# A change to a kernel

A Trainium2 kernel in raw Bass. Each change is traced through the code before it is run; then its result is given, and at the end why.

## The inputs

The reference program's inputs, by name, type and shape:

~~~text
x: float32 [4, 128, 64, 64]
L0_conv_dw_w: float32 [128, 1, 3, 3]
L0_conv_dw_b: float32 [128]
L0_conv_scale: float32 [1]
L0_conv_ln1_g: float32 [64]
L0_conv_ln1_b: float32 [64]
L0_conv_in_proj_w: float32 [256, 64]
L0_conv_conv_w: float32 [128, 1, 3, 3]
L0_conv_conv_b: float32 [128]
L0_conv_x_proj_w: float32 [4, 36, 128]
L0_conv_dt_w: float32 [4, 128, 4]
L0_conv_dt_b: float32 [4, 128]
L0_conv_A_logs: float32 [512, 16]
L0_conv_Ds: float32 [512]
L0_conv_out_norm_g: float32 [128]
L0_conv_out_norm_b: float32 [128]
L0_conv_out_proj_w: float32 [64, 128]
L0_conv_in_gamma: float32 [128]
L0_conv_in_beta: float32 [128]
L1_conv_ln0_g: float32 [128]
L1_conv_ln0_b: float32 [128]
L1_conv_ln1_g: float32 [128]
L1_conv_ln1_b: float32 [128]
L1_conv_ln2_g: float32 [128]
L1_conv_ln2_b: float32 [128]
L1_conv_W_out: float32 [128, 128]
L1_conv_W_whiten: float32 [128, 128]
L1_conv_W_key: float32 [512, 128]
L1_conv_W_recep: float32 [128, 128]
L1_conv_W_value: float32 [128, 512]
L2_conv_w_off: float32 [18, 64, 3, 3]
L2_conv_b_off: float32 [18]
L2_conv_w_def: float32 [64, 64, 3, 3]
L2_conv_b_def: float32 [64]
L2_conv_w_qkv: float32 [128, 64, 1, 1]
L2_conv_b_qkv: float32 [128]
L3_conv_kernel_td: float32 [128, 1, 9, 128]
L3_conv_kernel_dt: float32 [128, 1, 9, 128]
L3_conv_kernel_lr: float32 [128, 1, 9, 128]
L3_conv_kernel_rl: float32 [128, 1, 9, 128]
~~~

## The kernel

This version passes the check below. Parts that the changes do not touch are left out, as marked.

~~~python
from contextlib import ExitStack
import numpy as np
import concourse.bass as bass
from concourse import mybir
F32 = mybir.dt.float32
BF16 = mybir.dt.bfloat16
I32 = mybir.dt.int32
U32 = mybir.dt.uint32
ALU = mybir.AluOpType
ACT = mybir.ActivationFunctionType
AX_X = mybir.AxisListType.X
C = 128
B = 4
H = W = 64
L = H * W
BANK = 512
NCH = L // BANK
ROWS = BANK // W
QUARTERS = 4
HP = H + 2
class Stage:
    FIRST = 110
    def __init__(self, nc, name, sems, first=FIRST):
        self.nc, self.first, self.count, self.held = nc, first, len(sems), ExitStack()
# ... lines 25 to 28 left out
    def end(self):
        self.nc.all_engine_barrier(sems_to_clear=range(self.first, self.first + self.count))
        self.held.close()
class LayerNorm:
    def __init__(self, st, banks, first, src, square, rstd, out, centre, avg, gain, bias, eps, name="", depth=2):
        self.st, self.banks, self.first, self.name, self.depth = st, banks, first, name, depth
        self.src, self.sq, self.rstd, self.out = src, square, rstd, out
        self.centre, self.avg, self.gain, self.bias, self.eps = centre, avg, gain, bias, eps
# ... lines 37 to 60 left out
        act.activation(self.part(self.rstd, i), self.var(i), ACT.Ln, bias=self.eps).then_inc(self.sem("logged"), 1)
# ... lines 62 to 121 left out
def layer0(nc, A, x_in, x_out):
    D = C // 2
    N = 16
    T = 1024
    PIECES = L // T
    DIRS = 4
# ... lines 128 to 133 left out
    with ExitStack() as ctx:
        def sb(name, shape, dt=F32):
            return ctx.enter_context(nc.sbuf_tensor("s0_" + name, shape, dt))
        ident = sb("ident", [C, C])
# ... lines 138 to 153 left out
        ds = sb("ds", [C, DIRS])
# ... lines 155 to 173 left out
        banks = ctx.enter_context(nc.psum_tensor("p0_banks", [C, 8, BANK], F32))
# ... lines 175 to 182 left out
        def vec(i):
            return vecs[:, i:i + 1]
# ... lines 185 to 193 left out
        def piece(i):
            return slice(i * BANK, (i + 1) * BANK)
# ... lines 196 to 198 left out
        st = Stage(nc, "l0w", ["loaded", "prep", "comb"])
# ... lines 200 to 206 left out
            def _(sp):
                for dst, src in loads:
                    full = tuple(slice(None) for _ in dst.shape)
                    sp.dma_start(dst[full], src[full]).then_inc(st["loaded"], 16)
                sp.wait_ge(st["loaded"], 16 * len(loads))
            @block.scalar
            def _(act):
                act.wait_ge(st["loaded"], 16 * len(loads))
                act.activation(a_neg[:, :], a_log[:, :], ACT.Exp).then_inc(st["prep"], 1)
            @block.tensor
            def _(pe):
                pe.wait_ge(st["loaded"], 16 * len(loads))
                for k in range(DIRS):
                    last = pe.matmul(banks[:, 0, k * C:(k + 1) * C], xdt[:, k, :], dtw[:, k, :],
                                     start=True, stop=True)
                last.then_inc(st["comb"], 1)
# ... lines 223 to 245 left out
                def _(sp):
                    load_quarters(sp, st, u, x_in, b)
                    sp.wait_ge(st["normed"], NCH)
                    sp.dma_start(normed[:, :], ut[D:C, :]).then_inc(st["ln_stored"], 16)
                    sp.wait_ge(st["ln_stored"], 16)
                @block.gpsimd
                def _(pool):
                    pool.memset(g_pad[:, 0, :], 0.0)
                    pool.memset(g_pad[:, HP - 1, :], 0.0)
                    pool.memset(g_pad[:, 1:1 + H, 0:1], 0.0)
                    pool.memset(g_pad[:, 1:1 + H, HP - 1:HP], 0.0).then_inc(st["border"], 1)
# ... lines 257 to 309 left out
        def bc_rows_of(g, part):
            k, at = pieces[g]
            c = at // T
            group = k % 2 * 2 + c // 2
            first = (group * 3 + part) * C + c % 2 * D + k // 2 * 2 * N
            return bc_parts[first:first + 2 * N, :]
        def row_of(g, n):
            k, at = pieces[g]
# ... lines 318 to 320 left out
        def branch_stage(br):
# ... lines 322 to 335 left out
            with nc.Block() as block:
# ... lines 337 to 349 left out
                def _(pool):
                    pool.tensor_copy(out_cur[:, :], out_w[:, bass.ds(br, 1), :].rearrange("p a c -> p (a c)"))
                @block.vector
                def _(dve):
                    def rest(q):
                        dve.wait_ge(st["hi"], q + 1)
                        if q >= 2:
                            dve.wait_ge(st["lo"], q - 1)
                        dve.tensor_tensor(hs[:, q % 2, :], cs[:, q % 2, :], hi_mid[:, q % 2, 0, :], ALU.subtract)\
                           .then_inc(st["rest"], 1)
                    def low(q):
                        dve.wait_ge(st["mid"], q + 1)
                        if q >= 2:
                            dve.wait_ge(stored[q % 2][2], 16 * (q // 2))
                        dve.tensor_tensor(split[:, q % 2, :], hs[:, q % 2, :], hi_mid[:, q % 2, 1, :],
                                          ALU.subtract).then_inc(st["lo"], 1)
# ... lines 366 to 395 left out
                def _(pe):
                    def group(q):
# ... lines 398 to 402 left out
                        for j in range(2):
                            for c in range(2):
                                at = (2 * (q % 2) + c) * T + j * BANK
# ... lines 406 to 431 left out
                def _(act):
# ... lines 433 to 443 left out
                    def hi(q):
                        act.wait_ge(st["kept"], q + 1)
                        if q >= 2:
                            act.wait_ge(stored[q % 2][0], 16 * (q // 2))
                        act.activation(hi_mid[:, q % 2, 0, :], cs[:, q % 2, :], ACT.Copy).then_inc(st["hi"], 1)
# ... lines 449 to 454 left out
                    def mid(q):
                        act.wait_ge(st["rest"], q + 1)
                        if q >= 2:
                            act.wait_ge(stored[q % 2][1], 16 * (q // 2))
                        act.activation(hi_mid[:, q % 2, 1, :], hs[:, q % 2, :], ACT.Copy).then_inc(st["mid"], 1)
# ... lines 460 to 480 left out
        def scan_stage():
# ... lines 482 to 497 left out
            AHEAD = 3
# ... lines 499 to 513 left out
            def src(g, lo=0, n=T):
                k, at = pieces[g]
# ... lines 516 to 520 left out
            with nc.Block() as block:
                @block.sync
                def _(sp):
                    def load_b(s):
                        at = pool_until[s] - 1
# ... lines 526 to 596 left out
                def _(act):
# ... lines 598 to 626 left out
                    def carry_on(s):
                        end = 0 if pieces[s // N][0] >= 2 else T - 1
# ... lines 629 to 654 left out
                def _(dve):
# ... lines 656 to 659 left out
                    def times_b(s):
                        g, n, at = s // N, s % N, dve_until[s] - 1
# ... lines 662 to 668 left out
                    def keep_y(g):
                        k, at = pieces[g]
# ... lines 671 to 681 left out
                    for s in range(S):
# ... lines 683 to 695 left out
                        first = g % PIECES == 0
# ... lines 697 to 706 left out
                def _(pool):
# ... lines 708 to 711 left out
                    def times_b(s):
                        g = s // N
                        at = pool_until[s] - 1
# ... lines 715 to 736 left out
        def output_stage():
# ... lines 738 to 740 left out
            with nc.Block() as block:
                @block.sync
                def _(sp):
                    sp.dma_start(ut[0:D, :], normed[:, :]).then_inc(st["ln_loaded"], 16)
                    sp.wait_ge(st["ln_loaded"], 16)
                @block.vector
                def _(dve):
                    rows, cols = y_row.rearrange("p (h w) -> p h w", w=W), y_col.rearrange("p (w h) -> p h w", h=H)
# ... lines 749 to 763 left out
                def _(act):
                    act.preload_act_table_set(TABLES)
                    for i in range(NCH + 1):
                        if i < NCH:
                            norm.act_square(act, i)
                        if i >= 1:
                            norm.act_rstd(act, i - 1)
# ... lines 771 to 785 left out
        def finish_stage(b):
            st = Stage(nc, "l0e", LOAD_SEMS + ["dve", "logged", "std", "scaled", "leaky", "sum", "stored"])
            with nc.Block() as block:
                @block.sync
                def _(sp):
                    load_quarters(sp, st, u, x_in, b)
                    for q in range(QUARTERS):
                        sp.wait_ge(st["sum"], q + 1)
                        sp.dma_start(x_out[bass.ts(b, C), quarter(q)], u[:, quarter(q)]).then_inc(st["stored"], 16)
                    sp.wait_ge(st["stored"], 16 * QUARTERS)
                @block.scalar
                def _(act):
                    act.preload_act_table_set(TABLES)
                    act.wait_ge(st["dve"], 2)
                    act.activation(mv[:, 5:6], mv[:, 1:2], ACT.Ln, bias=eps[:, :]).then_inc(st["logged"], 1)
# ... lines 801 to 803 left out
                    for q in range(QUARTERS):
                        act.activation(xd[:, quarter(q)], xd[:, quarter(q)], ACT.Identity, scale=mv[:, 7:8],
                                       bias=mv[:, 4:5]).then_inc(st["scaled"], 1)
# ... lines 807 to 836 left out
def layer1(nc, A, x_in, x_out):
    HB = 4
    with ExitStack() as ctx:
        def sb(name, shape, dt=F32):
            return ctx.enter_context(nc.sbuf_tensor("s1_" + name, shape, dt))
# ... lines 842 to 863 left out
        banks = ctx.enter_context(nc.psum_tensor("p1_banks", [C, 8, BANK], F32))
        def vec(i):
            return vecs[:, i:i + 1]
        def piece(i):
            return slice(i * BANK, (i + 1) * BANK)
        st = Stage(nc, "l1w", ["loaded", "comb"])
# ... lines 870 to 872 left out
        with nc.Block() as block:
            @block.sync
            def _(sp):
                for dst, src in loads:
                    full = tuple(slice(None) for _ in dst.shape)
                    sp.dma_start(dst[full], src[full]).then_inc(st["loaded"], 16)
                sp.wait_ge(st["loaded"], 16 * len(loads))
            @block.tensor
            def _(pe):
                pe.wait_ge(st["loaded"], 16 * len(loads))
                pe.matmul(banks[:, 0, :], w_whiten[:, :], w_key[:, :], start=True, stop=True)
                pe.matmul(banks[:, 1, 0:C], w_whiten[:, :], w_recep[:, :], start=True, stop=True)\
                  .then_inc(st["comb"], 1)
            @block.vector
            def _(dve):
                dve.memset(eps[:, :], 1e-5)
                dve.wait_ge(st["comb"], 1)
                dve.tensor_copy(key_comb[:, :], banks[:, 0, :])
                dve.tensor_copy(recep_comb[:, :], banks[:, 1, 0:C])
        st.end()
        class Sigmoid:
# ... lines 894 to 897 left out
            def act_abs(self, act, i):
                act.activation(sig[:, piece(i)], self.src(i), ACT.Abs).then_inc(self.st["abs_done"], 1)
# ... lines 900 to 903 left out
            def act_log_sum(self, act, i):
                act.wait_ge(self.st["exp_done"], i + 1)
                act.activation(sig[:, piece(i)], sig[:, piece(i)], ACT.Ln, bias=1.0).then_inc(self.st["log_done"], 1)
            def dve_logsig(self, dve, i):
                dve.wait_ge(self.st["log_done"], i + 1)
                dve.scalar_tensor_tensor(sig[:, piece(i)], self.src(i), 0.0, sig[:, piece(i)], ALU.min,
                                         ALU.subtract).then_inc(self.st["logsig"], 1)
            def act_exp(self, act, i):
                act.wait_ge(self.st["logsig"], i + 1)
                act.activation(sig[:, piece(i)], sig[:, piece(i)], ACT.Exp).then_inc(self.st["sig_done"], 1)
        def attend_stage(b):
            names = ("one_", "two_", "three_")
            st = Stage(nc, "l1a", GN_SEMS + [s for name in names for s in ln_sems(name)] + Sigmoid.SEMS
# ... lines 917 to 930 left out
                def _(sp):
                    load_quarters(sp, st, x, x_in, b)
# ... lines 933 to 990 left out
        def feed_stage(b):
# ... lines 992 to 994 left out
            with nc.Block() as block:
                @block.tensor
                def _(pe):
                    def values(i):
# ... lines 999 to 1004 left out
                        last.then_inc(st["value"], 1)
# ... lines 1006 to 1019 left out
                def _(act):
                    act.preload_act_table_set(TABLES)
                    for i in range(NCH + 1):
                        if i < NCH:
                            for j in range(HB):
                                act.wait_ge(st["key"], HB * i + j + 1)
                                if i >= 2:
                                    act.wait_ge(st["value"], i - 1)
# ... lines 1028 to 1035 left out
                def _(dve):
                    for i in range(NCH + 1):
# ... lines 1038 to 1043 left out
                        if i >= 1:
# ... lines 1045 to 1047 left out
                            dve.wait_ge(st["value"], k + 1)
# ... lines 1049 to 1051 left out
                            dve.tensor_tensor(t[:, p], t[:, p], sig[:, p], ALU.add).then_inc(st["summed"], 1)
                            dve.wait_ge(st["summed"], k + 1)
# ... lines 1054 to 1056 left out
                def _(sp):
                    for q in range(QUARTERS):
                        sp.wait_ge(st["out"], (q + 1) * NCH // QUARTERS)
                        sp.dma_start(x_out[bass.ts(b, C), quarter(q)], x[:, quarter(q)]).then_inc(st["stored"], 16)
                    sp.wait_ge(st["stored"], 16 * QUARTERS)
            st.end()
        with nc.Fori(0, B) as b:
            attend_stage(b)
            feed_stage(b)
def layer2(nc, A, x_in, x_out):
    D = C // 2
    HD = C // 4
    TAPS = 9
    PAIRS = (TAPS + 1) // 2
    TILES = L // C
# ... lines 1072 to 1077 stand in the diff
    table = nc.dram_tensor("corner_table", [ER * ER, 4 * D], F32).ap()
    with ExitStack() as ctx:
        def sb(name, shape, dt=F32):
            return ctx.enter_context(nc.sbuf_tensor("s2_" + name, shape, dt))
        ident = sb("ident", [C, C])
        gavg = sb("gavg", [C, C])
        w_off = sb("w_off", [C, 6, HD])
        w_def = sb("w_def", [C, PAIRS, D])
        w_q4 = sb("w_q4", [C, C])
        w_k4 = sb("w_k4", [C, C])
        w_z = sb("w_z", [C, C])
        w_v = sb("w_v", [C, HD])
        vecs = sb("vecs", [C, 4])
        b_v = sb("b_v", [C, HD])
        b_off = sb("b_off", [C, 2 * TAPS])
        grid = sb("grid", [C, TILES, 2 * TAPS])
        eps = sb("eps", [C, 1])
# ... lines 1095 to 1101 stand in the diff
        frac = sb("frac", [C, 2, TILES, 2 * TAPS])
# ... lines 1103 to 1117 stand in the diff
        max_part = sb("max_part", [TILES, 3, C], BF16)
        stats = sb("stats", [C, NCH * 6])
# ... lines 1120 to 1131 stand in the diff
                 (vecs, A["l2_vecs"]), (b_v, A["l2_b_v"]), (b_off, A["l2_b_off"]), (grid, A["l2_grid"])]
        with nc.Block() as block:
            @block.sync
            def _(sp):
                for dst, src in loads:
                    full = tuple(slice(None) for _ in dst.shape)
                    sp.dma_start(dst[full], src[full]).then_inc(st["loaded"], 16)
                sp.wait_ge(st["loaded"], 16 * len(loads))
            @block.vector
            def _(dve):
# ... lines 1142 to 1149 stand in the diff
                                  ALU.add)
        st.end()
        def norm_stage(b):
            st = Stage(nc, "l2a", GN_SEMS)
            gn_dve, gn_pe, gn_act = group_norm(st, out, g[:, :], stats, mv, banks[:, 7, :], gavg[:, :],
                                               eps[:, :])
            with nc.Block() as block:
                @block.sync
                def _(sp):
                    load_quarters(sp, st, out, x_in, b)
                @block.tensor
                def _(pe):
                    gn_pe(pe)
                @block.scalar
                def _(act):
                    act.preload_act_table_set(TABLES)
                    gn_act(act)
                    act.wait_ge(st["gn_done"], 1)
                    act.activation(pad2[D:C, 1:1 + H, 0:W], g[0:D, :].rearrange("p (h w) -> p h w", w=W), ACT.Copy)
                @block.vector
                def _(dve):
                    gn_dve(dve)
                    dve.wait_ge(st["gn_done"], 1)
                    dve.tensor_copy(pad2[0:D, 1:1 + H, 1:1 + W], g[0:D, :].rearrange("p (h w) -> p h w", w=W))
            st.end()
        def corner_stage():
# ... lines 1176 to 1179 left out
            with nc.Block() as block:
                @block.tensor
                def _(pe):
# ... lines 1183 to 1189 left out
                    for q in range(2):
                        for m in range(6):
                            dy, dx = m // 2, 2 * (m % 2)
                            for j in range(4):
                                row = (4 * q + j) * ROWS + dy
                                last = pe.matmul(banks[j * HD:(j + 1) * HD, q, :], w_off[:, m, :],
                                                 pad2[:, row:row + ROWS, dx:dx + W], start=(m == 0), stop=(m == 5))
                        last.then_inc(st["off_row"], 1)
                    for q in range(2):
                        pe.wait_ge(st["off_kept"], q + 1)
                        for c in range(4):
                            last = pe.matmul(banks[:, 4 + q, c * C:(c + 1) * C],
                                             off_rows[:, q * BANK + c * C:q * BANK + (c + 1) * C],
                                             ident[:, :], start=True, stop=True)
                    last.then_inc(st["offset"], 1)
                    for t in range(TILES):
                        last = pe.matmul(banks[:, 6 + t // OFF, (t % OFF) * HD:(t % OFF + 1) * HD],
# ... lines 1207 to 1217 stand in the diff
                        n = min(SH, (i + 1) * GROUP) - i * GROUP
                        act.wait_ge(st["row"], i + 1)
                        act.activation(rows[:, i * GROUP:i * GROUP + n, :].rearrange("p a b -> p (a b)"),
                                       banks[0:ER, 2 + i % 2, 0:n * C], ACT.Copy).then_inc(st["row_done"], 1)
                    for q in range(2):
                        act.wait_ge(st["off_row"], q + 1)
                        act.activation(off_rows[:, piece(q)], banks[:, q, :], ACT.Copy).then_inc(st["off_kept"], 1)
                    act.wait_ge(st["v_sum"], 2)
                    act.activation(v_t[:, :, HD:D], v_t[:, :, HD:D], ACT.Gelu).then_inc(st["v_done"], 1)
                    for i in range(NCH):
# ... lines 1228 to 1233 stand in the diff
                    sp.wait_ge(st["row_done"], ROW_BANKS)
                    sp.dma_start(t3[:, :, 0:C], rows[:, 0:ER, :]).then_inc(st["table_0"], 16)
                    sp.dma_start(t3[:, :, C:2 * C], rows[:, 1:SH, :]).then_inc(st["table_1"], 16)
                    sp.wait_ge(st["table_0"], 16)
                    sp.wait_ge(st["table_1"], 16)
                @block.vector
                def _(dve):
                    count = [0]
                    def done(instruction):
# ... lines 1243 to 1261 left out
                    pairs = low[:, :, :].rearrange("p t (k a) -> p (t k) a", a=2)
                    flat = index_f[:, :, :].rearrange("p t k -> p (t k)")
                    done(dve.scalar_tensor_tensor(flat, pairs[:, :, 0], float(ER), pairs[:, :, 1], ALU.mult, ALU.add))
                    done(dve.tensor_scalar(index[:, :], flat, float(ER + 1), None, ALU.add))
# ... lines 1266 to 1269 left out
                    done(last)
                    dve.wait_ge(st["v"], 1)
                    for h in range(2):
                        dve.tensor_tensor(v_t[:, h * OFF:(h + 1) * OFF, HD:D],
                                          banks[:, 6 + h, :].rearrange("p (t d) -> p t d", d=HD),
# ... lines 1275 to 1373 stand in the diff
                    for t in range(TILES):
                        for j in range(NCH):
                            if j == AHEAD and t + 1 < TILES:
# ... lines 1377 to 1383 stand in the diff
                    dve.wait_ge(st["m"], 1)
                    dve.tensor_scalar(neg_max[:, :], neg_max[:, :], -1.0, None, ALU.mult).then_inc(st["m"], 1)
                    dve.wait_ge(st["mt"], 1)
                    dve.tensor_copy(max_rows[:, :], banks[0:TILES, SCORE, 0:C]).then_inc(st["part"], 1)
                    for j in range(3):
                        dve.wait_ge(st["part"], 2 * j + 1)
                        dve.tensor_copy(max_part[:, j, :], max_rows[:, :]).then_inc(st["part"], 1)
                        if j < 2:
                            dve.wait_ge(st["part"], 2 * j + 2)
                            dve.tensor_tensor(max_rows[:, :], max_rows[:, :], max_part[:, j, :], ALU.subtract)\
                               .then_inc(st["part"], 1)
                @block.tensor
                def _(pe):
                    def convolve(t):
                        pe.wait_ge(st["copied"], t + 1)
                        if t % GROUP == 0 and t > 0:
                            pe.wait_ge(st["gelu"], t // GROUP)
                        for m in range(PAIRS):
                            n = C if 2 * m + 1 < TAPS else D
                            last = pe.matmul(banks[0:D, CONV, (t % GROUP) * C:(t % GROUP + 1) * C],
                                             w_def[0:n, m, :], sampled[0:n, t % 2, m, :],
                                             start=(m == 0), stop=(m == PAIRS - 1))
# ... lines 1406 to 1434 stand in the diff
                      .then_inc(st["mt"], 1)
                @block.scalar
                def _(act):
                    def gelu(i):
                        act.wait_ge(st["conv"], GROUP * (i + 1))
                        act.activation(out[0:D, piece(i)], banks[0:D, CONV, :], ACT.Gelu,
                                       bias=vecs[0:D, 3:4]).then_inc(st["gelu"], 1)
                    for t in range(TILES):
                        act.wait_ge(st["summed"], t + 1)
# ... lines 1444 to 1451 stand in the diff
                    gelu(NCH - 1)
                @block.sync
                def _(sp):
# ... lines 1455 to 1469 stand in the diff
            with nc.Block() as block:
                @block.tensor
                def _(pe):
                    def values(n):
                        step, m = n // PAIRS_K, n % PAIRS_K
                        pe.wait_ge(st["prob"], n + 1)
                        if m == 0 and step >= 2:
# ... lines 1477 to 1497 stand in the diff
                    act.preload_act_table_set(TABLES)
# ... lines 1499 to 1507 stand in the diff
                def _(dve):
                    for step in range(UNROLL):
                        acc = banks[:, 6 + step % 2, :]
                        dve.wait_ge(st["used"], PAIRS_K * (step + 1))
                        if step >= 1:
                            dve.wait_ge(st["final"], 3 * step)
                        dve.tensor_copy(sums[D:C, :], acc[0:D, :]).then_inc(st["final"], 1)
                        dve.wait_ge(st["final"], 3 * step + 1)
                        dve.tensor_tensor(sums[D:C, :], sums[D:C, :], acc[D:C, :], ALU.add)\
                           .then_inc(st["final"], 1)
                        dve.wait_ge(st["final"], 3 * step + 2)
                        dve.reciprocal(recip[D + HD:C, :], sums[D:D + HD, :]).then_inc(st["acc_read"], 1)
                        dve.wait_ge(st["acc_read"], step + 1)
# ... lines 1521 to 1523 left out
        def store_stage(b):
            st = Stage(nc, "l2g", ["added", "stored"])
            with nc.Block() as block:
                @block.vector
                def _(dve):
                    for q in range(QUARTERS):
                        dve.tensor_tensor(out[:, quarter(q)], out[:, quarter(q)], g[:, quarter(q)], ALU.add)\
                           .then_inc(st["added"], 1)
                @block.sync
                def _(sp):
                    for q in range(QUARTERS):
                        sp.wait_ge(st["added"], q + 1)
                        sp.dma_start(x_out[bass.ts(b, C), quarter(q)], out[:, quarter(q)]).then_inc(st["stored"], 16)
                    sp.wait_ge(st["stored"], 16 * QUARTERS)
            st.end()
# ... lines 1539 to 1545 stand in the diff
            store_stage(b)
def layer3(nc, A, x_in, x_out):
    TAPS = 9
    EDGE = TAPS // 2
    LP = EDGE + W + EDGE
    STEPS = W - 1
    UNROLL = 21
    HALF = B // 2
    with ExitStack() as ctx:
        def sb(name, shape, dt=F32):
            return ctx.enter_context(nc.sbuf_tensor("s3_" + name, shape, dt))
        gavg = sb("gavg", [C, C])
        eps = sb("eps", [C, 1])
        taps = sb("taps", [C, 4, TAPS, C])
# ... lines 1560 to 1564 left out
        banks = ctx.enter_context(nc.psum_tensor("p3_banks", [C, 8, BANK], F32))
        st = Stage(nc, "l3w", ["loaded"])
        with nc.Block() as block:
            @block.sync
            def _(sp):
                sp.dma_start(gavg[:, :], A["gavg"][:, :]).then_inc(st["loaded"], 16)
                for n, name in enumerate(("l3_td", "l3_dt", "l3_lr", "l3_rl")):
                    sp.dma_start(taps[:, n, :, :], A[name]).then_inc(st["loaded"], 16)
                sp.wait_ge(st["loaded"], 80)
            @block.vector
            def _(dve):
                dve.memset(eps[:, :], 1e-5)
                for b in range(B):
                    for lo in (0, EDGE + W):
                        dve.memset(lines[:, :, b, lo:lo + EDGE], 0.0)
                        dve.memset(turned[:, :, b, lo:lo + EDGE], 0.0)
# ... lines 1581 to 1587 left out
                def _(sp):
                    load_quarters(sp, st, x, x_in, b)
                @block.tensor
                def _(pe):
                    gn_pe(pe)
                @block.scalar
                def _(act):
                    act.preload_act_table_set(TABLES)
                    gn_act(act)
                @block.vector
                def _(dve):
                    gn_dve(dve)
# ... lines 1600 to 1632 left out
        def sweep(buf, n_taps, sign, name):
            with nc.Fori(0, STEPS // UNROLL) as r:
                first = r * UNROLL + 1 if sign > 0 else (W - 2) - r * UNROLL
# ... lines 1636 to 1638 left out
        st = Stage(nc, "l3d", ["turned"])
        with nc.Block() as block:
            @block.vector
            def _(dve):
                for b in range(0, B, 2):
                    dve.tensor_copy(turned[:, :, b, EDGE:EDGE + H],
                                    lines[:, :, b, EDGE:EDGE + W].rearrange("p h w -> p w h"))
            @block.scalar
            def _(act):
                for b in range(1, B, 2):
                    act.activation(turned[:, :, b, EDGE:EDGE + H],
                                   lines[:, :, b, EDGE:EDGE + W].rearrange("p h w -> p w h"), ACT.Copy)
# ... lines 1651 to 1653 left out
        def store_stage(b):
            st = Stage(nc, "l3g", LOAD_SEMS + ["added", "stored"])
            with nc.Block() as block:
                @block.sync
                def _(sp):
                    load_quarters(sp, st, x, x_in, b)
                    for q in range(QUARTERS):
                        sp.wait_ge(st["added"], q + 1)
                        sp.dma_start(x_out[bass.ts(b, C), quarter(q)], x[:, quarter(q)]).then_inc(st["stored"], 16)
                    sp.wait_ge(st["stored"], 16 * QUARTERS)
                @block.vector
                def _(dve):
                    for q in range(QUARTERS):
                        rows = slice(q * H // QUARTERS, (q + 1) * H // QUARTERS)
# ... lines 1668 to 1683 left out
def constants():
    ident = np.eye(C, dtype=np.float32)
# ... lines 1686 to 1691 left out
def l0_layout(inputs):
    def g(name):
        return np.asarray(inputs["L0_conv_" + name])
    D = C // 2
# ... lines 1696 to 1725 left out
def l2_layout(inputs):
    def g(name):
        return np.asarray(inputs["L2_conv_" + name])
    D, HD = C // 2, C // 4
# ... lines 1730 to 1740 left out
    w_z = np.zeros((D, C), np.float32)
# ... lines 1742 to 1775 left out
~~~

## The check

Each version is built for the chip and then run in the instruction-level simulator with its race detector on. The run must end, and the outputs must be finite and agree with the reference within bounds. A version can fail by a data race, a semaphore race, a deadlock, NaN or inf, wrong values, a read of memory that it has not written, or a refusal by the build. The simulator fills memory that was never written with NaN and refuses most reads of bytes that still belong to an earlier tile.

## Change 1, to the kernel above

~~~diff
--- before.py
+++ after.py
@@ -1072,6 +1072,8 @@
     ER = H + 2
     SH, SW = ER + 1, ER + 2
     GROUP = 4
+    CORNER_BUFS = 4
+    STRIPS = C // HD
     IB = BANK
     UNROLL = 4
     SCALE = float(C) ** -0.5
@@ -1095,7 +1097,6 @@
         g = sb("g", [C, L])
         pad2 = sb("pad2", [C, SH, SW])
         out = sb("out", [C, L])
-        rows = sb("rows", [ER, SH, C])
         pos = sb("pos", [C, TILES, 2 * TAPS])
         whole = sb("whole", [C, TILES, 2 * TAPS], I32)
         low = sb("low", [C, TILES, 2 * TAPS])
@@ -1103,15 +1104,15 @@
         index_f = sb("index_f", [C, TILES, TAPS])
         index = sb("index", [C, TILES * TAPS], I32)
         corner_w = sb("corner_w", [C, TILES, TAPS, 4])
-        corners = sb("corners", [C, 2, TAPS, 4 * D])
+        corners = sb("corners", [C, CORNER_BUFS, TAPS, 4 * D])
         weighed = sb("weighed", [C, 2, 4, TAPS * D])
         sampled = sb("sampled", [C, 2, PAIRS, C])
-        q_a = sb("q_a", [C, L], BF16)
-        k_a = sb("k_a", [C, L], BF16)
-        q_b = sb("q_b", [C, L], BF16)
-        k_b = sb("k_b", [C, L], BF16)
+        q4 = sb("q4", [C, L])
+        k4 = sb("k4", [C, L])
+        ones = sb("ones", [C, C], BF16)
+        max_rep = sb("max_rep", [C, L], BF16)
         v_t = sb("v_t", [C, TILES, D])
-        probs = sb("probs", [C, 2, 2, IB])
+        probs = sb("probs", [C, 4, 2, IB])
         row_max = sb("row_max", [C, TILES, NCH])
         neg_max = sb("neg_max", [C, TILES])
         max_rows = sb("max_rows", [TILES, C])
@@ -1120,12 +1121,15 @@
         mv = sb("mv", [C, 8])
         banks = ctx.enter_context(nc.psum_tensor("p2_banks", [C, 8, BANK], F32))
         scratch = corners[:, :, :, :].rearrange("p a b c -> p (a b c)")
+        rows = scratch[0:ER, 0:SH * C].rearrange("p (s c) -> p s c", c=C)
         recip, sums = scratch[:, 0:IB], scratch[:, IB:2 * IB]
         off_rows = weighed[:, :, :, :].rearrange("p a b c -> p (a b c)")[:, 0:2 * BANK]
         def vec(i):
             return vecs[:, i:i + 1]
         def piece(i):
             return slice(i * BANK, (i + 1) * BANK)
+        def strip(n):
+            return slice(n * HD, (n + 1) * HD)
         st = Stage(nc, "l2w", ["loaded"])
         loads = [(ident, A["ident"]), (gavg, A["gavg"]), (w_off, A["l2_w_off"]), (w_def, A["l2_w_def"]),
                  (w_q4, A["l2_w_q4"]), (w_k4, A["l2_w_k4"]), (w_z, A["l2_w_z"]), (w_v, A["l2_w_v"]),
@@ -1142,8 +1146,7 @@
                 dve.memset(eps[:, :], 1e-5)
                 dve.memset(pad2[:, :, :], 0.0)
                 dve.memset(v_t[:, :, 0:HD], 1.0)
-                dve.memset(k_b[:, :], 1.0)
-                dve.memset(q_b[:, :], 0.0)
+                dve.memset(ones[:, :], 1.0)
                 dve.wait_ge(st["loaded"], 16 * len(loads))
                 dve.tensor_tensor(grid[:, :, :], grid[:, :, :],
                                   b_off[:, :].rearrange("p (a k) -> p a k", a=1).to_broadcast([C, TILES, 2 * TAPS]),
@@ -1207,11 +1210,11 @@
                                          g[:, t * C:(t + 1) * C], w_v[:, :], start=True, stop=True)
                     last.then_inc(st["v"], 1)
                     pe.wait_ge(st["row_done"], ROW_BANKS)
-                    for i in range(NCH):
+                    for i in range(3 * NCH):
                         if i >= 2:
                             pe.wait_ge(st["z_done"], i - 1)
-                        pe.matmul(banks[:, 2 + i % 2, :], w_z[:, :], g[:, piece(i)], start=True, stop=True)\
-                          .then_inc(st["z"], 1)
+                        pe.matmul(banks[:, 2 + i % 2, :], (w_z, w_q4, w_k4)[i // NCH][:, :], g[:, piece(i % NCH)],
+                                  start=True, stop=True).then_inc(st["z"], 1)
                 @block.scalar
                 def _(act):
                     for i in range(ROW_BANKS):
@@ -1228,6 +1231,10 @@
                         act.wait_ge(st["z"], i + 1)
                         act.activation(out[D:D + HD, piece(i)], banks[D:D + HD, 2 + i % 2, :], ACT.Gelu,
                                        bias=vecs[D:D + HD, 2:3]).then_inc(st["z_done"], 1)
+                    for i in range(NCH, 3 * NCH):
+                        act.wait_ge(st["z"], i + 1)
+                        act.activation((q4, k4)[i // NCH - 1][:, piece(i % NCH)], banks[:, 2 + i % 2, :], ACT.Gelu,
+                                       bias=vec(i // NCH - 1)).then_inc(st["z_done"], 1)
                 @block.sync
                 def _(sp):
                     t3 = table.rearrange("(y x) c -> x y c", y=ER)
@@ -1275,99 +1282,37 @@
                                           b_v[:, :].rearrange("p (a d) -> p a d", a=1).to_broadcast([C, OFF, HD]),
                                           ALU.add).then_inc(st["v_sum"], 1)
             st.end()
-        def split_stage():
-            st = Stage(nc, "l2d", ["proj", "gelu", "hi", "rest", "mid", "low"])
-            def dst(n):
-                return (piece(n // 2), scratch[:, (n % 2) * BANK:(n % 2 + 1) * BANK], q_a if n % 2 == 0 else k_a)
-            with nc.Block() as block:
-                @block.tensor
-                def _(pe):
-                    for n in range(2 * NCH):
-                        if n >= 2:
-                            pe.wait_ge(st["gelu"], n - 1)
-                        pe.matmul(banks[:, n % 2, :], (w_q4 if n % 2 == 0 else w_k4)[:, :], g[:, piece(n // 2)],
-                                  start=True, stop=True).then_inc(st["proj"], 1)
-                @block.scalar
-                def _(act):
-                    def value(n):
-                        p, w, a = dst(n)
-                        act.wait_ge(st["proj"], n + 1)
-                        if n >= 2:
-                            act.wait_ge(st["low"], n - 1)
-                        act.activation(w, banks[:, n % 2, :], ACT.Gelu, bias=vec(n % 2)).then_inc(st["gelu"], 1)
-                    def hi(n):
-                        p, w, a = dst(n)
-                        act.wait_ge(st["gelu"], n + 1)
-                        act.activation(a[:, p], w, ACT.Copy).then_inc(st["hi"], 1)
-                    def mid(n):
-                        p, w, a = dst(n)
-                        act.wait_ge(st["rest"], n + 1)
-                        rows = slice(D, C) if n % 2 == 0 else slice(HD, D)
-                        act.activation(a[rows, p], w[rows], ACT.Copy).then_inc(st["mid"], 1)
-                    value(0)
-                    hi(0)
-                    for n in range(1, 2 * NCH):
-                        value(n)
-                        mid(n - 1)
-                        hi(n)
-                    mid(2 * NCH - 1)
-                @block.vector
-                def _(dve):
-                    def rest(n):
-                        p, w, a = dst(n)
-                        dve.wait_ge(st["hi"], n + 1)
-                        if n % 2 == 0:
-                            dve.tensor_copy(q_b[0:HD, p], q_a[0:HD, p])
-                        else:
-                            dve.tensor_copy(k_b[HD:D, p], k_a[0:HD, p])
-                        dve.tensor_tensor(w, w, a[:, p], ALU.subtract).then_inc(st["rest"], 1)
-                    def low(n):
-                        p, w, a = dst(n)
-                        dve.wait_ge(st["rest"], n + 1)
-                        if n % 2 == 1:
-                            dve.tensor_copy(k_a[C - HD:C, p], w[C - HD:C])
-                        dve.wait_ge(st["mid"], n + 1)
-                        if n % 2 == 0:
-                            dve.tensor_tensor(q_b[HD:D, p], w[D:D + HD], q_a[D:D + HD, p], ALU.subtract)\
-                               .then_inc(st["low"], 1)
-                        else:
-                            dve.tensor_tensor(k_b[0:HD, p], w[HD:D], k_a[HD:D, p], ALU.subtract)\
-                               .then_inc(st["low"], 1)
-                    for n in range(2 * NCH):
-                        rest(n)
-                        low(n)
-            st.end()
         def deform_stage(b):
             st = Stage(nc, "l2c", ["weighed", "summed", "copied", "conv", "gelu",
                                    "score", "reduced", "m", "mt", "part", "placed", "x_loaded"])
-            dma = Stage(nc, "l2c", ["gathered_0", "gathered_1"], first=200)
-            gathered = [dma["gathered_0"], dma["gathered_1"]]
-            CONV, SCORE = 4, 5
-            AHEAD = 3
+            dma = Stage(nc, "l2c", [f"gathered_{n}" for n in range(CORNER_BUFS)], first=200)
+            gathered = [dma[f"gathered_{n}"] for n in range(CORNER_BUFS)]
+            CONV, SCORE, RING = 2, 3, 5
+            AHEAD = 4
             with nc.Block() as block:
                 @block.gpsimd
                 def _(pool):
                     for t in range(TILES):
-                        if t >= 2:
-                            pool.wait_ge(st["weighed"], t - 1)
+                        if t >= CORNER_BUFS:
+                            pool.wait_ge(st["weighed"], t - CORNER_BUFS + 1)
                         for k in range(TAPS):
                             at = t * TAPS + k
                             pool.indirect_dma_start(
-                                out=corners[:, t % 2, k, :], out_offset=None, in_=table[:, :],
+                                out=corners[:, t % CORNER_BUFS, k, :], out_offset=None, in_=table[:, :],
                                 in_offset=bass.IndirectOffsetOnAxis(ap=index[:, at:at + 1].bitcast(U32), axis=0),
-                            ).then_inc(gathered[t % 2], 16)
+                            ).then_inc(gathered[t % CORNER_BUFS], 16)
                     for done in gathered:
-                        pool.wait_ge(done, 16 * TAPS * (TILES // 2))
+                        pool.wait_ge(done, 16 * TAPS * (TILES // CORNER_BUFS))
                     pool.dma_reset(range(dma.first, dma.first + dma.count))
                 @block.vector
                 def _(dve):
                     def weigh(t):
-                        dve.wait_ge(gathered[t % 2], 16 * TAPS * (t // 2 + 1))
+                        dve.wait_ge(gathered[t % CORNER_BUFS], 16 * TAPS * (t // CORNER_BUFS + 1))
                         if t >= 2:
                             dve.wait_ge(st["summed"], t - 1)
                         dve.tensor_tensor(
                             weighed[:, t % 2, :, :].rearrange("p c (k d) -> p k c d", d=D),
-                            corners[:, t % 2, :, :].rearrange("p k (c d) -> p k c d", d=D),
+                            corners[:, t % CORNER_BUFS, :, :].rearrange("p k (c d) -> p k c d", d=D),
                             corner_w[:, t, :, :].rearrange("p k (c a) -> p k c a", a=1)
                             .to_broadcast([C, TAPS, 4, D]), ALU.mult).then_inc(st["weighed"], 1)
                     weigh(0)
@@ -1377,7 +1322,7 @@
                                 weigh(t + 1)
                             n = t * NCH + j
                             dve.wait_ge(st["score"], n + 1)
-                            dve.tensor_reduce(row_max[:, t, j:j + 1], banks[:, SCORE + n % 3, :], AX_X, ALU.max)\
+                            dve.tensor_reduce(row_max[:, t, j:j + 1], banks[:, SCORE + n % RING, :], AX_X, ALU.max)\
                                .then_inc(st["reduced"], 1)
                     dve.wait_ge(st["reduced"], NCH * TILES)
                     dve.tensor_reduce(neg_max[:, :], row_max[:, :, :], AX_X, ALU.max).then_inc(st["m"], 1)
@@ -1406,29 +1351,34 @@
                         last.then_inc(st["conv"], 1)
                     def score(t, j):
                         n = t * NCH + j
-                        if n >= 3:
-                            pe.wait_ge(st["reduced"], n - 2)
-                        pe.matmul(banks[:, SCORE + n % 3, :], q_a[:, t * C:(t + 1) * C], k_a[:, piece(j)],
-                                  start=True, stop=False)
-                        pe.matmul(banks[:, SCORE + n % 3, :], q_b[0:D, t * C:(t + 1) * C], k_b[0:D, piece(j)],
-                                  start=False, stop=True).then_inc(st["score"], 1)
+                        if n >= RING:
+                            pe.wait_ge(st["reduced"], n - RING + 1)
+                        pe.matmul(banks[:, SCORE + n % RING, :], q4[strip(j % STRIPS), t * C:(t + 1) * C],
+                                  k4[strip(j % STRIPS), piece(j)], start=True, stop=True).then_inc(st["score"], 1)
+                    def sum_corners(t, m):
+                        for c in range(4):
+                            w = weighed[:, t % 2, c, 2 * m * D:2 * m * D + (C if 2 * m + 1 < TAPS else D)]
+                            if 2 * m + 1 < TAPS:
+                                to = banks[:, t % 2, m * C:(m + 1) * C]
+                            else:
+                                to = banks[D:C, CONV, (t % GROUP) * C:(t % GROUP + 1) * C]
+                            last = pe.matmul(to, w, ident[:, :], start=(c == 0), stop=(c == 3))
+                        if m == PAIRS - 1:
+                            last.then_inc(st["summed"], 1)
                     for t in range(TILES):
+                        for j in range(STRIPS):
+                            score(t, j)
                         pe.wait_ge(st["weighed"], t + 1)
                         if t >= 2:
                             pe.wait_ge(st["copied"], t - 1)
-                        for m in range(PAIRS):
-                            n = C if 2 * m + 1 < TAPS else D
-                            bank, at = 2 * (t % 2) + m // 4, (m % 4) * C
-                            for c in range(4):
-                                last = pe.matmul(banks[0:n, bank, at:at + C], weighed[:, t % 2, c, m * C:m * C + n],
-                                                 ident[:, :], start=(c == 0), stop=(c == 3))
-                            if m == PAIRS - 1:
-                                last.then_inc(st["summed"], 1)
-                            score(t, m)
+                        sum_corners(t, 0)
+                        sum_corners(t, 1)
                         if t >= 1:
                             convolve(t - 1)
-                        for j in range(PAIRS, NCH):
+                        for j in range(STRIPS, NCH):
                             score(t, j)
+                        for m in range(2, PAIRS):
+                            sum_corners(t, m)
                     convolve(TILES - 1)
                     pe.wait_ge(st["m"], 2)
                     pe.matmul(banks[0:TILES, SCORE, 0:C], neg_max[:, :], ident[:, :], start=True, stop=True)\
@@ -1444,8 +1394,9 @@
                         if t >= 2:
                             act.wait_ge(st["conv"], t - 1)
                         act.activation(sampled[:, t % 2, 0:4, :].rearrange("p a b -> p (a b)"),
-                                       banks[:, 2 * (t % 2), :], ACT.Copy)
-                        act.activation(sampled[0:D, t % 2, 4, :], banks[0:D, 2 * (t % 2) + 1, 0:C], ACT.Copy)\
+                                       banks[:, t % 2, :], ACT.Copy)
+                        act.activation(sampled[0:D, t % 2, 4, :],
+                                       banks[D:C, CONV, (t % GROUP) * C:(t % GROUP + 1) * C], ACT.Copy)\
                            .then_inc(st["copied"], 1)
                         if t % GROUP == 0 and t > 0:
                             gelu(t // GROUP - 1)
@@ -1455,15 +1406,16 @@
                     sp.dma_start(g[:, :], x_in[bass.ts(b, C), :]).then_inc(st["x_loaded"], 16)
                     sp.wait_ge(st["part"], 6)
                     for j in range(3):
-                        sp.dma_start(q_b[D + j:D + j + 1, :].rearrange("p (t q) -> p t q", t=TILES),
-                                     max_part[:, j, :]).then_inc(st["placed"], 16)
-                    sp.wait_ge(st["placed"], 48)
+                        for n in range(STRIPS):
+                            sp.dma_start(max_rep[n * HD + j:n * HD + j + 1, :].rearrange("p (t q) -> p t q", t=TILES),
+                                         max_part[:, j, :]).then_inc(st["placed"], 16)
+                    sp.wait_ge(st["placed"], 16 * 3 * STRIPS)
                     sp.wait_ge(st["x_loaded"], 16)
             st.end()
             dma.end()
         def attention_stage(i):
             st = Stage(nc, "l2f", ["score", "prob", "used", "final", "acc_read"])
-            KB = D + 3
+            PARTS = 3
             PAIRS_K = TILES // 2
             def queries(step):
                 return bass.ds(i * (UNROLL * IB) + step * IB, IB)
@@ -1477,21 +1429,32 @@
                             pe.wait_ge(st["acc_read"], step - 1)
                         for j in range(2):
                             last = pe.matmul(banks[j * D:(j + 1) * D, 6 + step % 2, :], v_t[:, 2 * m + j, :],
-                                             probs[:, n % 2, j, :], start=(m == 0), stop=(m == PAIRS_K - 1))
+                                             probs[:, n % 4, j, :], start=(m == 0), stop=(m == PAIRS_K - 1))
                         last.then_inc(st["used"], 1)
-                    for n in range(UNROLL * PAIRS_K):
+                    def score(n):
                         step, m = n // PAIRS_K, n % PAIRS_K
                         if n >= 3:
                             pe.wait_ge(st["prob"], n - 2)
                         for j in range(2):
-                            keys = slice((2 * m + j) * C, (2 * m + j + 1) * C)
-                            bank = 2 * (n % 3) + j
-                            pe.matmul(banks[:, bank, :], k_a[:, keys], q_a[:, queries(step)], start=True, stop=False)
-                            last = pe.matmul(banks[:, bank, :], k_b[0:KB, keys], q_b[0:KB, queries(step)],
+                            on = strip(2 * (n % 2) + j)
+                            pe.matmul(banks[:, 2 * (n % 3) + j, :], k4[on, (2 * m + j) * C:(2 * m + j + 1) * C],
+                                      q4[on, queries(step)], start=True, stop=False)
+                    def less_max(n):
+                        for j in range(2):
+                            first = HD * (2 * (n % 2) + j)
+                            last = pe.matmul(banks[:, 2 * (n % 3) + j, :], ones[first:first + PARTS, :],
+                                             max_rep[first:first + PARTS, queries(n // PAIRS_K)],
                                              start=False, stop=True)
                         last.then_inc(st["score"], 1)
-                        if n >= 1:
+                    for n in range(0, UNROLL * PAIRS_K, 2):
+                        score(n)
+                        score(n + 1)
+                        less_max(n)
+                        less_max(n + 1)
+                        if n >= 2:
+                            values(n - 2)
                             values(n - 1)
+                    values(UNROLL * PAIRS_K - 2)
                     values(UNROLL * PAIRS_K - 1)
                 @block.scalar
                 def _(act):
@@ -1499,9 +1462,9 @@
                     for n in range(UNROLL * PAIRS_K):
                         b = 2 * (n % 3)
                         act.wait_ge(st["score"], n + 1)
-                        if n >= 2:
-                            act.wait_ge(st["used"], n - 1)
-                        act.activation(probs[:, n % 2, :, :].rearrange("p a b -> p (a b)"),
+                        if n >= 4:
+                            act.wait_ge(st["used"], n - 3)
+                        act.activation(probs[:, n % 4, :, :].rearrange("p a b -> p (a b)"),
                                        banks[:, b:b + 2, :].rearrange("p a b -> p (a b)"), ACT.Exp, scale=SCALE)\
                            .then_inc(st["prob"], 1)
                 @block.vector
@@ -1539,7 +1502,6 @@
         with nc.Fori(0, B) as b:
             norm_stage(b)
             corner_stage()
-            split_stage()
             deform_stage(b)
             with nc.Fori(0, L // (IB * UNROLL)) as i:
                 attention_stage(i)
~~~

### Trace

**Step 1, inventory in diff order.**
- Constants: `CORNER_BUFS = 4`, `STRIPS = C // HD` = 4.
- `rows` loses its tensor and becomes a view of `scratch` (the bytes of `corners`).
- `corners` goes to 4 slots and `probs` to 4. `q_a/k_a/q_b/k_b` are replaced by fp32 `q4`, `k4` and bf16 `ones`, `max_rep`. `strip(n)` is new.
- `l2w`: the memsets of `k_b/q_b` become a memset of `ones`.
- Corner stage: the z loop runs 24 trips on banks 2 and 3, with new Gelu writes of `q4/k4`.
- `split_stage` and its call are removed.
- Deform stage: 4 gather semaphores at 200..203, `CONV, SCORE, RING = 2, 3, 5`, `AHEAD = 4`. Corner sums go to banks 0/1 and to `banks[D:C, CONV]`. Scores use K=32 strips, and the PE order changes.
- SP: 12 placement DMAs into `max_rep`, final wait 192.
- Attention: score and `less_max` in pairs, `probs` modulo 4, `used` wait n-3.

**Step 2, SBUF space.** Does it fit? The change is -34304 (rows), +18432 (corners), -32768+32768, +256, +8192 (`max_rep`), +8192 (`probs`) = +768 B. Totals per partition: constants through `eps` 7260; `g`, `pad2`, `out` 16384+18224+16384 gives 58252; pos/whole/low 6912, frac 4608, index_f and index 2304, corner_w 4608 gives 76684; corners 36864, weighed 18432, sampled 5120 gives 137100; q4/k4 32768, ones 256, max_rep 8192, v_t 8192, probs 16384 gives 202892; the small ones 2656 give 205548. The Trainium skill's SBUF page gives about 208 KiB usable, so about 7,200 B remain.

**Step 3, `rows` in `scratch`.** It needs 67·128 = 8576 floats, and `scratch` has 4·9·256 = 9216. ACT writes it in the corner stage. SP reads it after `row_done` and waits `table_0` and `table_1` before the stage ends. Gathers into `corners` start only after the `st.end()` barrier. `off_rows` lives in `weighed`, so it does not meet it. The previous user, `recip/sums`, is behind a barrier. DVE lines 1243 to 1261 are left out and unchanged.

**Step 4, projections.** i=0 follows `row_done >= ROW_BANKS`, so banks 2/3 are free. i=8 waits `z_done >= 7`, which is the read of i=6 in the same bank. i=23 waits 22, the read of i=21. ACT for i=8..15 picks `q4`, `vec(0)`; for 16..23 it picks `k4`, `vec(1)`, matching `w_q4`, `w_k4` at `i // NCH` 1 and 2. `g` is the same normed tensor that the removed stage read. SP overwrites it only in the deform stage, after a barrier. Every piece of `q4/k4` is written before its first read.

**Step 5, is one strip the whole dot product?** The removed code took rows 0:32 as the high part, rows 32:64 and 64:128 as copies for the middle and low parts, and summed cross terms. That works only if the four 32-row blocks hold the same channels. The layout lines are left out and untouched. One fp32 strip then gives q·k, and the scale is unchanged.

**Step 6, gathers.** t=4 waits `weighed >= 1`, slot 0 read by `weigh(0)`. t=31 waits 28, `weigh(27)`, slot 3. `weigh(t)` waits 144·(t//4+1). The slot's next 9 DMAs are issued only after that weigh, so no later increment can fill the count. The final wait is 144·8 = 1152, which is 8 tiles per slot.

**Step 7, bank CONV.** ACT reads `banks[D:C, CONV]` for tile t; can PE write that bank meanwhile? The read follows `summed` t+1. PE's next write to bank 2 is `convolve(t)`, which waits `copied >= t+1`, and `sum_corners(t+1, 4)` comes after it. `gelu(0)` runs in ACT trip 4 after `summed` 5. The next bank 2 write is `convolve(4)`, which waits `gelu >= 1`. No overlap exists, even counted by whole bank. Flags: `convolve` touches quadrants 0-1, the tail sums quadrants 2-3, and each group finishes before the next opens there. The M=64 output at partition 64 is a legal column tile.

**Step 8, banks 0/1 and `weighed`.** At t=2 PE waits `copied >= 1`, so bank 0's tile 0 was copied. `sum_corners(t,0)` and `(t,1)` precede `convolve(t-1)` but write bank t%2 while ACT may still read bank (t-1)%2. ACT's two copies run in order on one FIFO, and the increment is on the second. `weigh(t+1)` waits `summed >= t`, so slot (t+1)%2 is free. `sampled` slot t%2 waits `conv >= t-1`, which is `convolve(t-2)`.

**Step 9, score ring.** n=5 waits `reduced >= 1`, bank 3 read. n=255 waits 251, the read of 250, in the same bank 3. Two writes of different strips into one bank are always separated by that reduce, so the row-tile collision rule of the Trainium skill's PSUM page is kept. The `mt` transpose into bank 3 waits `m >= 2`, after all reduces.

**Step 10, deadlock in deform?** First trip: DVE `weigh(0)`, PE scores 0..3, sums 0 and 1, scores 4..7; score 7 needs `reduced` 3. DVE reduces 0..3, then `weigh(1)` needs only gathers, then reduces 4..7. Middle t=10: score 83 needs `reduced` 79; DVE in trip 9 did `weigh(10)` at j=4, needing `summed` 9, which PE signalled at the end of trip 8. `weigh(11)` at trip 10, j=4 needs `summed` 10, the end of PE trip 9, already past. `convolve(9)` needs `copied` 10, and ACT needs `conv` 8 for it, issued in trip 8. Last: `convolve(31)` waits `copied` 32. No cycle appears.

**Step 11, `max_rep`.** Rows 32n+j for j in 0..2 are filled from `max_part` after `part` 6; SP waits 16·12 = 192. `less_max` reads exactly `first:first+3`, first in 0, 32, 64, 96, so no unwritten row is read. `ones` is fully set. Both operands are bf16 with matching start partitions.

**Step 12, attention.** `score(n)` opens banks 2(n%3)+j; n=3 waits `prob >= 1`. At n=4, `score(4)` waits 2 and `score(5)` waits 3; those exps need `less_max(0..2)`, all issued. Could `start=True` of `score(n+1)` disturb group n? They use different banks. `less_max(n)` uses the same row strip as `score(n)`, so two row tiles never share a bank unordered. `values(n-1)` at trip n waits `prob` n, whose scores exist. `probs` slot: exp 4 waits `used >= 1`, `values(0)`; exp 63 waits 60, `values(59)`, slot 3. The tail runs `values(62)` and `values(63)`. `values(32)` waits `acc_read` 1, reached from `used` 16. No cycle.

**Step 13, weighing.** No fault was found. The riskiest new access is the tail sum sharing bank CONV, closed by `pe.wait_ge(st["copied"], t + 1)` in `convolve`. Residual doubt lies in the unseen layout and in how the build takes K=3 and K=32 operands at partition 96, which the skill's TensorE page lists as a legal start. The version is expected to pass.

Verdict before the run: it passes the check (chance of passing: 88 in 100).

### Result

The version was refused by the build.

~~~text
AssertionError: matmul with a register-addressed operand needs every operand at partition 0; lhsT starts at partition 32
  line 1507, in layer2: attention_stage(i)
  line 1423, in attention_stage: @block.tensor
  line 1450, in _: score(n)
  line 1440, in score: pe.matmul(banks[:, 2 * (n % 3) + j, :], k4[on, (2 * m + j) * C:(2 * m + j + 1) * C],
~~~

## Trying a fix

The message refuses `pe.matmul` in `score(n)`: a matmul with a register-addressed operand needs every operand at partition 0, but lhsT starts at partition 32. At n = 0, j = 1, `on` is `strip(1)`, rows 32:64. The moving operand `q4[on, queries(step)]` is addressed through `bass.ds(i * (UNROLL * IB) + step * IB, IB)`, and `i` is the variable of `nc.Fori`. The removed attention matmuls started at partition 0; the change moved them to strips and kept the register. `less_max` has the same slip in `max_rep[first:first + PARTS, queries(...)]`. The deform strips have fixed columns and were traced earlier. A repair that keeps the strips must make the query columns constant. Partition 0 alone would give up the strips, and copies would need buffers and waits. The loop has only 4096 // 2048 = 2 trips, so unrolling it serves both matmuls.

~~~diff
--- before.py
+++ after.py
@@ -1415,9 +1415,10 @@
             dma.end()
         def attention_stage(i):
-            st = Stage(nc, "l2f", ["score", "prob", "used", "final", "acc_read"])
+            st = Stage(nc, f"l2f{i}", ["score", "prob", "used", "final", "acc_read"])
             PARTS = 3
             PAIRS_K = TILES // 2
             def queries(step):
-                return bass.ds(i * (UNROLL * IB) + step * IB, IB)
+                first = i * (UNROLL * IB) + step * IB
+                return slice(first, first + IB)
             with nc.Block() as block:
                 @block.tensor
@@ -1504,5 +1505,5 @@
             corner_stage()
             deform_stage(b)
-            with nc.Fori(0, L // (IB * UNROLL)) as i:
+            for i in range(L // (IB * UNROLL)):
                 attention_stage(i)
             store_stage(b)
~~~

With `i` equal to 0 or 1, `queries` gives constant slices, 0:512 up to 3584:4096, so neither `score` nor `less_max` holds a register. No tensor is added. Each stage ends in its barrier and semaphore clear before the next begins, and the two stages have different names. The remaining risks are a left-out use of `i` or `queries`, and a later refusal of the three-row bf16 operands at partitions 32 to 96. Both look small. Chance of passing: 83 in 100.

The patched version passed the check.

The run confirms that constant query columns clear the refusal for `score`, and that `less_max` is accepted with them; the check runs it in the simulator, not on a chip. The patch cures the fault for the check and keeps the strips. It gives up the `Fori` loop: the stage is emitted twice. The renaming hunk was not tested alone. That each attention stage ends in a barrier rests on left-out lines. No other printed matmul shows the slip.

## Why change 1 failed

The deciding rule comes from the message alone: in this builder, a register in one operand's address binds every operand of that matmul to partition 0. Before the change the query index was just as dynamic, but `k_a[:, keys]`, `q_a[:, ...]`, `k_b[0:KB, keys]` and `q_b[0:KB, ...]` all met that rule. That `less_max` would also have been refused follows from it, but no run showed it.

On a chip. The build refuses this version, so no program exists and nothing reaches a chip.

The trace in hindsight. Step 12 stopped short. It counted semaphores, banks and `probs` slots for `score(n)` and `less_max(n)`, but never expanded `queries(step)` to its loop register. Step 11 likewise closed on "matching start partitions", and step 13 on partition 96 being a listed legal start. That start is legal by the Trainium skill's TensorE page; the narrower rule for register addresses is the builder's, and the message supplies it.

The printed code showed the contrast. The deform stage's `q4[strip(j % STRIPS), t * C:(t + 1) * C]` has a Python integer `t`, while the attention stage combines a nonzero strip with a register offset. Step 13 did name operand acceptance as a residual doubt, yet tied it to K=3, K=32 and partition 96 instead of the dynamic index. Its expectation of a pass was false, and its choice of the tail sum as the riskiest new access missed these operands.

Step 5 described the removed split too loosely: rows 32:64 of `q_a` and rows 64:96 of `k_a` kept the high part. Its conclusion, that the four 32-row blocks must hold the same channels, does not depend on this.

To carry over. When a change moves a matmul operand off partition 0, or puts a register into an operand's address, expand every index in that call. If any operand is addressed through a register, such as a `Fori` variable, this builder requires all operands of that matmul to start at partition 0.
